# A change to a kernel

A Trainium2 kernel in raw Bass. Each change is traced through the code before it is run; then its result is given, and at the end why.

## The inputs

The reference program's inputs, by name, type and shape:

~~~text
L0_attn_x: float32 [8, 256, 128]
L0_attn_W_q: float32 [128, 128]
L0_attn_W_k: float32 [128, 128]
L0_attn_W_v: float32 [128, 128]
L0_attn_W_o: float32 [128, 128]
L0_ffn_gate_w: float32 [8, 128]
L0_ffn_shared_gate: float32 [256, 128]
L0_ffn_shared_up: float32 [256, 128]
L0_ffn_shared_down: float32 [128, 256]
L0_ffn_r_gate: float32 [8, 256, 128]
L0_ffn_r_up: float32 [8, 256, 128]
L0_ffn_r_down: float32 [8, 128, 256]
~~~

## The kernel

This version passes the check below. Parts that the changes do not touch are left out, as marked.

~~~python
from contextlib import ExitStack
import concourse.bass as bass
from concourse import mybir
from concourse.alu_op_type import AluOpType as ALU
import numpy as np
ACT = mybir.ActivationFunctionType
AX = mybir.AxisListType
F32 = mybir.dt.float32
BF16 = mybir.dt.bfloat16
I32 = mybir.dt.int32
U32 = mybir.dt.uint32
P = 128
D = 128
B, L = 8, 256
H, DH = 16, 8
F = 256
E = 8
N = B * L
TILES = N // P
CHUNK = 4
CHUNKS = TILES // CHUNK
SLOT_TILES = TILES + E - 1
LOAD = 4
LOADS = -(-SLOT_TILES // LOAD)
ROW = D + 1
EPS = 1e-5
KROWS = 64
MCOL = 6 * DH
QUADS = H // 4
def build(nc, x_in, wqkv_in, wo_in, wgate_in, shgu_in, shdn_in, rgu_in, rdn_in, tab_in, tabb_in, out):
    ctx = ExitStack()
    with ctx:
        def sb(name, shape, dt):
            return ctx.enter_context(nc.sbuf_tensor(name, shape, dt))
        def sem(name):
            return ctx.enter_context(nc.semaphore(name))
        def sems(name, n):
            return [sem(f"{name}{i}") for i in range(n)]
        x = sb("x", [P, TILES, D], F32)
        wqkv = sb("wqkv", [D, 3 * D], F32)
        wo = sb("wo", [D, D], F32)
        wgate = sb("wgate", [D, 32], F32)
        shgu = sb("shgu", [D, 2 * F], F32)
        shdn = sb("shdn", [P, 2, D], F32)
        rgu = sb("rgu", [D, E * 2 * F], F32)
        rdn = sb("rdn", [P, E * 2 * D], F32)
        tab = sb("tab", [P, TAB_COLS], F32)
        tabb = sb("tabb", [P, TABB_COLS], BF16)
        ident = tab[:, 0:P]
        cos = tab[:, P:P + 2 * DH].rearrange("p (t n) -> p t n", t=2)
        sin = tab[:, P + 2 * DH:P + 4 * DH].rearrange("p (t n) -> p t n", t=2)
        o = P + 4 * DH
        steps128 = tab[:, o:o + 16]
        before = tab[:, o + 16:o + 80].rearrange("p (e f) -> p e f", e=E)
        eminus8 = tab[:, o + 80:o + 88]
        tile_no = tab[:, o + 88:o + 88 + SLOT_TILES]
        token_no = tab[:, o + 88 + SLOT_TILES:o + 88 + SLOT_TILES + TILES]
# ... lines 58 to 83 left out
        slotf = sb("slotf", [P, TILES], F32)
        slot = sb("slot", [P, TILES], U32)
        ended = sb("ended", [1, SLOT_TILES, E], F32)
        expertf = sb("expertf", [1, SLOT_TILES], F32)
        expert = sb("expert", [1, SLOT_TILES], I32)
        xs = sb("xs", [P, TILES, ROW], F32)
        sgate = sb("sgate", [P, 2, 512], F32)
        sh = sb("sh", [P, 2, 2, 512], F32)
        xg = sb("xg", [P, SLOT_TILES, ROW], F32)
        spare = sb("spare", [P, SLOT_TILES], I32)
        xgT = sb("xgT", [P, 2, P], F32)
        rsg = sb("rsg", [P, 2, F], F32)
        rh = sb("rh", [P, 2, F], F32)
        rhT = sb("rhT", [P, 2, 2, P], F32)
        ys = sb("ys", [P, SLOT_TILES, D], F32)
        yg = xs[:, :, 0:D]
        xs_dram = nc.dram_tensor("xs_sorted", (SLOT_TILES * P, ROW), F32, kind="Internal").ap()
        xs_slots = xs_dram.rearrange("(j p) d -> p j d", p=P)
        y_dram = nc.dram_tensor("y_by_token", (N + SLOT_TILES * P, D), F32, kind="Internal").ap()
        stats2 = sb("stats2", [P, 2, 6], F32)
        meanvar2 = sb("meanvar2", [P, 2, 2, 2], F32)
        rstd2 = sb("rstd2", [P, 2, 2], F32)
        xn2 = sb("xn2", [P, 2, 2, D], F32)
        xnT2 = sb("xnT2", [D, 2, L], F32)
        rc = sb("rc", [P, 2, 2 * D], F32)
        rs = sb("rs", [P, 2, 2 * D], F32)
# ... lines 110 to 123 left out
        bank = [ctx.enter_context(nc.psum_tensor(f"bank{i}", [P, 512], F32)) for i in range(8)]
        work, sbank, stbank, pvbank = bank[0:2], bank[2:4], bank[4:7], bank[7]
        x_loaded = sems("x_loaded", CHUNKS)
        gate_loaded = sem("gate_loaded")
        tab_loaded, shw_loaded, rw_loaded, aw_loaded = (sem(n) for n in ("tab_loaded", "shw_loaded", "rw_loaded", "aw_loaded"))
        consts_set, slots_set, slots_cleared = sem("consts_set"), sem("slots_set"), sem("slots_cleared")
        ln_stats, ln_rstd, xn_ready = sem("ln_stats"), sem("ln_rstd"), sem("xn_ready")
        xT_filled, xT_copied = sem("xT_filled"), sem("xT_copied")
        lgT_filled, lgT_copied, lg_filled, lg_copied = (sem(n) for n in ("lgT_filled", "lgT_copied", "lg_filled", "lg_copied"))
        top_ready, tanh_ready, score_ready, onehot_ready = (sem(n) for n in ("top_ready", "tanh_ready", "score_ready", "onehot_ready"))
        rank_filled, slot_ready, xs_ready, scattered = (sem(n) for n in ("rank_filled", "slot_ready", "xs_ready", "scattered"))
        expert_ready = sem("expert_ready")
        sg_filled, su_filled, ssilu, sh_ready, sy_filled, sy_added = (sem(n) for n in ("sg_filled", "su_filled", "ssilu", "sh_ready", "sy_filled", "sy_added"))
        xg_loaded = sems("xg_loaded", LOADS)
        gT_filled, gT_copied, gu_filled, rsilu, rh_ready = (sem(n) for n in ("gT_filled", "gT_copied", "gu_filled", "rsilu", "rh_ready"))
        hT_filled, hT_copied, ry_filled, ys_ready = (sem(n) for n in ("hT_filled", "hT_copied", "ry_filled", "ys_ready"))
        y_scattered, y_loaded = sem("y_scattered"), sems("y_loaded", CHUNKS)
        ffn_added, out_stored = sem("ffn_added"), sem("out_stored")
        waited = sem("waited")
        dve_step, pool_step = sem("dve_step"), sem("pool_step")
        uses = ["back", "qa", "ka", "mb", "oT", "wo", "xT", "qb", "kb", "ma"]
        lag = dict(back=-1, qa=1, ka=1, mb=0, oT=-1, wo=-1, xT=3, qb=1, kb=1, ma=1)
        filled = {n: sem("filled_" + n) for n in uses + ["qkv0", "qkv1"]}
        emptied = {n: sem("emptied_" + n) for n in uses + ["qkv0", "qkv1"]}
        a_stats, a_rstd, a_xn = sem("a_stats"), sem("a_rstd"), sem("a_xn")
        roped, rotated, part1, rem_ready, part2, part3, vx_ready = (sem(n) for n in ("roped", "rotated", "part1", "rem_ready", "part2", "part3", "vx_ready"))
        s_filled, s_reduced, m_split = sem("s_filled"), sem("s_reduced"), sem("m_split")
        st_filled, exp_done, pv_done, pv_copied = sem("st_filled"), sem("exp_done"), sem("pv_done"), sem("pv_copied")
        o_ready = sem("o_ready")
        def wait_apart(eng, s, value):
            eng.wait_ge(s, value)
            if not isinstance(value, int):
                eng.sem_inc(waited, 1)
        class Steps:
            def __init__(self, eng, s):
                self.eng, self.s, self.n, self.moved = eng, s, 0, 0
            def link(self, ins):
                ins.then_inc(self.s, 1)
                self.n += 1
                wait_apart(self.eng, self.s, self.n + self.moved)
            def loop(self, i, start, step, body, per, turns):
                first = self.n
                self.moved = (i - start) * (per // step)
                body()
                assert self.n == first + per, self.n - first
                self.n, self.moved = first + per * turns, 0
        PAR = 2
        FIRST_LOOPED, END_LOOPED = 2, B - 3 - (B - 3 - 2) % PAR
        class Turn:
            def __init__(self, i, u, looped):
                self.i, self.u, self.v, self.looped = i, u, 1 - u, looped
                has = lambda k: looped or 0 <= i + k < B
                self.e, self.m, self.pr, self.nx, self.nx2, self.f = (has(k) for k in (0, 1, 2, 3, 4, -1))
            def early(self, late):
                c = None if self.looped else self.i - late - (B - CHUNKS + 1)
                return c if c is not None and 0 <= c < CHUNKS - 1 else None
            def from_(self, first):
                return self.looped or self.i >= first
        HH = H // 2
        EARLY_TURNED = ((0, 2), (0, 4), (1, 2))
        def st_bank(u, h):
            return (h + u) % 3
        def st_before(u, h):
            return next(d for d in range(1, H) if st_bank(u if d <= h else 1 - u, (h - d) % H) == st_bank(u, h))
        def attention(eng, turn, steps=None, per=0):
            for i in range(-3, FIRST_LOOPED):
                turn(Turn(i, i % PAR, False))
            with eng.Fori(FIRST_LOOPED // PAR, END_LOOPED // PAR) as w:
                i = w * PAR
                def body():
                    for k in range(PAR):
                        turn(Turn(i + k, k, True))
                if steps is None:
                    body()
                else:
                    steps.loop(i, FIRST_LOOPED, PAR, body, per, (END_LOOPED - FIRST_LOOPED) // PAR)
            for i in range(END_LOOPED, B + 1):
                turn(Turn(i, i % PAR, False))
        def routed(turn):
            for j in range(-1, SLOT_TILES + 1):
                turn(j, j % 2, lambda d, j=j: 0 <= j + d < SLOT_TILES)
        block = ctx.enter_context(nc.Block())
        @block.sync
        def _(sp):
            xv = x_in.rearrange("(c i p) d -> c p i d", p=P, i=CHUNK)
            sp.dma_start(x[:, 0:CHUNK, :], xv[0]).then_inc(x_loaded[0], 16)
            sp.dma_start(tab[:], tab_in).then_inc(tab_loaded, 16)
            sp.dma_start(tabb[:], tabb_in).then_inc(tab_loaded, 16)
            sp.dma_start(wgate[:], wgate_in).then_inc(gate_loaded, 16)
            for c in range(1, CHUNKS):
                sp.dma_start(x[:, c * CHUNK:(c + 1) * CHUNK, :], xv[c]).then_inc(x_loaded[c], 16)
            sp.dma_start(shgu[:], shgu_in).then_inc(shw_loaded, 16)
            sp.dma_start(shdn[:], shdn_in).then_inc(shw_loaded, 16)
            sp.wait_ge(slots_set, 1)
            sp.dma_start(xs_slots, xg[:]).then_inc(slots_cleared, 16)
            sp.dma_start(rgu[:], rgu_in).then_inc(rw_loaded, 16)
            sp.dma_start(rdn[:], rdn_in).then_inc(rw_loaded, 16)
            sp.dma_start(wqkv[:], wqkv_in).then_inc(aw_loaded, 16)
            sp.dma_start(wo[:], wo_in).then_inc(aw_loaded, 16)
            for n in range(2):
                sp.wait_ge(scattered, 16 * TILES * (n + 1))
                for k in range(LOADS):
                    j0, j1 = k * LOAD, min((k + 1) * LOAD, SLOT_TILES)
                    sp.dma_start(xg[:, j0:j1, :], xs_slots[:, j0:j1, :]).then_inc(xg_loaded[k], 16)
                if n == 0:
                    for k in range(LOADS):
                        sp.wait_ge(xg_loaded[k], 16)
                    sp.dma_start(xs_slots[:, :, D:ROW].bitcast(I32), spare[:].unsqueeze(2), allow_slow_non_contiguous=True).then_inc(slots_cleared, 16)
                sp.wait_ge(y_scattered, 16 * SLOT_TILES * (n + 1))
                yv = y_dram[0:N, :].rearrange("(c i p) d -> c p i d", p=P, i=CHUNK)
                for c in range(CHUNKS):
                    sp.dma_start(yg[:, c * CHUNK:(c + 1) * CHUNK, :], yv[c]).then_inc(y_loaded[c], 16)
            ov = out.rearrange("(c i p) d -> c p i d", p=P, i=CHUNK)
            for c in range(CHUNKS):
                sp.wait_ge(ffn_added, TILES + (c + 1) * CHUNK)
                sp.dma_start(ov[c], x[:, c * CHUNK:(c + 1) * CHUNK, :]).then_inc(out_stored, 16)
            sp.wait_ge(out_stored, 16 * CHUNKS)
        @block.gpsimd
        def _(pool):
            g = nc.gpsimd
            st = Steps(pool, pool_step)
            g.memset(neghalf[:], -0.5).then_inc(consts_set, 1)
            pool.wait_ge(consts_set, 1)
            def ffn_rstd(n, c):
                pool.wait_ge(ln_stats, n * CHUNKS + c + 1)
                s = slice(c * CHUNK, (c + 1) * CHUNK)
                st.link(g.tensor_scalar_add(rstd[:, s], meanvar[:, s, 1], EPS))
                g.tensor_tensor(rstd[:, s], rstd[:, s], neghalf[:, s], ALU.pow).then_inc(ln_rstd, 1)
            def scatter(n):
                pool.wait_ge(slot_ready, n + 1)
                pool.wait_ge(slots_cleared, 16 * (n + 1))
                for i in range(TILES):
                    pool.wait_ge(xs_ready, n * TILES + i + 1)
                    g.indirect_dma_start(
                        xs_dram, bass.IndirectOffsetOnAxis(ap=slot[:, i:i + 1], axis=0), xs[:, i, :], None,
                        bounds_check=SLOT_TILES * P - 1, oob_is_err=False).then_inc(scattered, 16)
            def scatter_results(n):
                for j in range(SLOT_TILES):
                    pool.wait_ge(xg_loaded[j // LOAD], 16 * (n + 1))
                    pool.wait_ge(ys_ready, n * SLOT_TILES + j + 1)
                    g.indirect_dma_start(
                        y_dram, bass.IndirectOffsetOnAxis(ap=xg[:, j, D:ROW].bitcast(U32), axis=0), ys[:, j, :], None,
                        bounds_check=N + SLOT_TILES * P - 1, oob_is_err=False).then_inc(y_scattered, 16)
            for c in range(CHUNKS):
                ffn_rstd(0, c)
            for u in range(2):
                g.memset(kT[u][:].bitcast(F32), 0.0).then_inc(consts_set, 1)
                g.memset(vx[u][:], 0.0).then_inc(consts_set, 1)
                g.memset(parts[u][:].bitcast(F32), 0.0).then_inc(consts_set, 1)
            pool.wait_ge(consts_set, 7)
            for u in range(2):
                v5 = vx[u][:].rearrange("p t (f s g) c -> p (t f) s g c", f=2, s=2)
                for s_ in range(2):
                    g.memset(v5[:, :, s_, :, 16 + s_:17 + s_], 1.0).then_inc(consts_set, 1)
                g.memset(parts[u][:, :, 1, :, MCOL:MCOL + 3], 1.0).then_inc(consts_set, 1)
            scatter(0)
            scatter_results(0)
            def turn(T):
                i, u, v = T.i, T.u, T.v
                def split_max(half):
                    w, h0, unit = (u, HH, 2 * i + 1) if half == 0 else (v, 0, 2 * i + 2)
                    wait_apart(pool, s_reduced, 8 * unit + 8)
                    m = negmax[:, w, :, h0:h0 + HH]
                    mc = [parts[w][:, :, 0, h0:h0 + HH, MCOL + k] for k in range(3)]
                    st.link(g.tensor_copy(mc[0], m))
                    st.link(g.tensor_tensor(mrem[:], m, mc[0], ALU.subtract))
                    st.link(g.tensor_copy(mc[1], mrem[:]))
                    g.tensor_tensor(mc[2], mrem[:], mc[1], ALU.subtract).then_inc(m_split, 1)
                def rotate(t):
                    if t == 0:
                        if T.from_(0):
                            wait_apart(pool, filled["mb"], i + 1)
                        g.memset(parts[u][:, :, 0, :, MCOL:MCOL + 3], 0.0)
                    wait_apart(pool, roped, 2 * (i + 2) + t + 1)
                    g.tensor_tensor(rot[:, t, :], rc[:, t, :], rs[:, t, :], ALU.add).then_inc(rotated, 1)
                def remainder(t):
                    wait_apart(pool, part1, 2 * (i + 2) + t + 1)
                    r3 = lambda a: a[:, t, :].rearrange("p (q h d) -> p (q h) d", q=2, h=H)
                    flat = parts[u][:, t].rearrange("p q h c -> p (q h) c")
                    g.tensor_tensor(r3(rem), r3(rot), flat[:, :, 2 * DH:3 * DH], ALU.subtract).then_inc(rem_ready, 1)
                def third(t):
                    wait_apart(pool, part2, 2 * (i + 2) + t + 1)
                    for q, at in ((0, 3), (1, 0)):
                        ins = g.tensor_tensor(
                            parts[u][:, t, q, :, at * DH:(at + 1) * DH], rem[:, t, q * D:(q + 1) * D].rearrange("p (h d) -> p h d", h=H),
                            parts[u][:, t, q, :, 5 * DH:6 * DH], ALU.subtract)
                    ins.then_inc(part3, 1)
                def values(t):
                    vs = vstage[:, v, t, :].rearrange("p (f s g d) -> p f s g d", f=2, s=2, g=4)
                    vd = vx[v][:, t].rearrange("p (f s g) c -> p f s g c", f=2, s=2)
                    for k in range(2):
                        ins = g.tensor_copy(vd[:, :, k, :, k * DH:(k + 1) * DH], vs[:, :, k])
                    if t == 1:
                        ins.then_inc(vx_ready, 1)
# ... lines 318 to 347 left out
        def _(act):
            a = nc.scalar
            def copy_chunk(n, c):
                act.wait_ge(xT_filled, n * CHUNKS + c + 1)
                a.copy(xnT[:, c * 512:(c + 1) * 512], bank[2 + c % 2][:]).then_inc(xT_copied, 1)
            def ffn(n):
                for c in range(CHUNKS - 1 if n else 0, CHUNKS):
                    copy_chunk(n, c)
                def silu(c):
                    act.wait_ge(sg_filled, n * CHUNKS + c + 1)
                    if n * CHUNKS + c:
                        act.wait_ge(sh_ready, n * CHUNKS + c)
                    for k in range(2):
                        ins = a.activation(sgate[:, k, :], bank[2 + k][:], ACT.Silu)
                        ins.then_inc(ssilu, 1)
                act.wait_ge(top_ready, n + 1)
                a.activation(tanh_half[:], top[:], ACT.Tanh, scale=0.5).then_inc(tanh_ready, 1)
                act.wait_ge(score_ready, n + 1)
                for i in range(TILES):
                    a.activation(xs[:, i, 0:D], xn[:, i, :], ACT.Copy, scale=score[:, i:i + 1]).then_inc(xs_ready, 1)
                    if i == 3:
                        silu(0)
                for c in range(1, CHUNKS):
                    silu(c)
                r = n * SLOT_TILES
                def copy_gT(j):
                    act.wait_ge(gT_filled, r + j + 1)
                    a.copy(xgT[:, j % 2, :], bank[j % 2][:, 0:P]).then_inc(gT_copied, 1)
                def turn(j, u, has):
                    if has(1):
                        act.wait_ge(gu_filled, r + j + 2)
                        if r + j + 1 >= 2:
                            act.wait_ge(rh_ready, r + j)
                        a.activation(rsg[:, 1 - u, :], bank[3 - u][:, 0:F], ACT.Silu).then_inc(rsilu, 1)
                    if has(3):
                        copy_gT(j + 3)
                    if has(0):
                        act.wait_ge(hT_filled, r + j + 1)
                        if r + j >= 2:
                            act.wait_ge(ry_filled, r + j - 1)
                        a.copy(rhT[:, u, :, :].rearrange("p k s -> p (k s)"), bank[4 + u][:, 0:2 * P]).then_inc(hT_copied, 1)
                copy_gT(0)
                copy_gT(1)
                routed(turn)
            def turn(T):
                i, u, v = T.i, T.u, T.v
                def exponentials(h):
                    act.wait_ge(st_filled, 16 * i + h + 1)
                    if T.from_(1) or h >= 8:
                        act.wait_ge(pv_done, 4 * i + (h // 4 - 1))
                    a.activation(probs[:, h % 8, :], stbank[st_bank(u, h)][:], ACT.Exp, scale=float(DH) ** -0.5).then_inc(exp_done, 1)
                def copy_keys(half):
                    name = ("ka", "kb")[half]
                    act.wait_ge(filled[name], i + 2)
                    src = work[uses.index(name) % 2][:].bitcast(BF16).rearrange("p (r s) -> p r s", r=4)
                    for k in range(2):
                        ins = a.copy(kT[v][64 * k:64 * k + 64, 4 * half:4 * half + 4, k, :], src[64 * k:64 * k + 64])
                    ins.then_inc(emptied[name], 1)
                def part(t, rows, src, into, ready, done):
                    act.wait_ge(ready, 2 * (i + 2) + t + 1)
                    if ready is rotated and T.from_(0):
                        act.wait_ge(filled["mb"], i + 1)
                    for q in range(2):
                        part_of = src[:, t, q * D:(q + 1) * D].rearrange("p (h d) -> p h d", h=H)
                        dst = parts[u][:, t, q, :, 0:MCOL].rearrange("p h (s d) -> p h s d", s=6)[:, :, into[q], :]
                        ins = a.copy(dst, part_of.unsqueeze(2).to_broadcast([P, H, rows, DH]))
                    ins.then_inc(done, 1)
                first = lambda t: part(t, 3, rot, (slice(0, 6, 2), slice(1, 4)), rotated, part1)
                second = lambda t: part(t, 2, rem, (slice(1, 6, 4), slice(4, 6)), rem_ready, part2)
                for half in range(2):
                    for s_ in range(HH):
                        if T.e:
                            exponentials(HH * half + s_)
                        if (half, s_) == (0, 1) and T.f:
                            act.wait_ge(pv_done, 4 * i)
                            a.copy(pvs[:].rearrange("p f s -> p (f s)"), pvbank[:]).then_inc(pv_copied, 1)
                        if (half, s_) == (1, 2) and T.f:
                            act.wait_ge(filled["oT"], i)
                            a.copy(oT[:], work[0][:, 0:L]).then_inc(emptied["oT"], 1)
                        if (half, s_) == (1, 7) and T.nx:
                            act.wait_ge(filled["xT"], i + 4)
                            a.copy(xnT2[:, v, :], work[0][:, 0:L]).then_inc(emptied["xT"], 1)
                        if not T.looped and i == B and (half, s_) in EARLY_TURNED:
                            copy_chunk(1, EARLY_TURNED.index((half, s_)))
                            if half:
                                a.activation(table_use[:, 2:3], neghalf[:, 0:1], ACT.Tanh)
                        if half and T.pr:
                            if s_ < 2:
                                first(s_)
                            if s_ in (3, 4):
                                second(s_ - 3)
                    if T.m:
                        copy_keys(half)
            act.wait_ge(consts_set, 1)
            a.activation(table_use[:, 0:1], neghalf[:, 0:1], ACT.Tanh)
            ffn(0)
# ... lines 444 to 447 left out
        def _(dve):
            v_ = nc.vector
            st = Steps(dve, dve_step)
            def normalise(o_, x_, mv, r_):
                return v_.tensor_scalar(o_, x_, mv, r_, ALU.subtract, ALU.mult)
            def moments(n, c):
                if n == 0:
                    dve.wait_ge(x_loaded[c], 16)
                else:
                    dve.wait_ge(emptied["wo"], 2 * c + 2)
                for i in range(c * CHUNK, (c + 1) * CHUNK):
                    ins = v_.bn_stats(stats[:, i, :], x[:, i, :])
                st.link(ins)
                for i in range(c * CHUNK, (c + 1) * CHUNK):
                    ins = v_.bn_aggr(meanvar[:, i, :], stats[:, i, :])
                ins.then_inc(ln_stats, 1)
            def normalise_chunk(n, c):
                dve.wait_ge(ln_rstd, n * CHUNKS + c + 1)
                for i in range(c * CHUNK, (c + 1) * CHUNK):
                    ins = normalise(xn[:, i, :], x[:, i, :], meanvar[:, i, 0:1], rstd[:, i:i + 1])
                    ins.then_inc(xn_ready, 1)
            def ffn(n):
# ... lines 470 to 474 left out
                normalise_chunk(n, CHUNKS - 1)
                dve.wait_ge(lgT_filled, n + 1)
                v_.tensor_copy(lgT[:], bank[7][:]).then_inc(lgT_copied, 1)
                dve.wait_ge(lg_filled, n + 1)
                src = bank[0][:].rearrange("p (c g k) -> p g c k", c=4, g=4)[:, :, :, 0:E]
                st.link(v_.tensor_copy(lg[:].rearrange("p (g c) e -> p g c e", g=4), src))
                lg_all = lambda a_: a_[:].unsqueeze(2).to_broadcast([P, TILES, E])
                v_.tensor_reduce(top[:], lg[:], AX.X, ALU.max).then_inc(top_ready, 1)
                dve.wait_ge(top_ready, n + 1)
                st.link(v_.tensor_tensor(is_top[:], lg[:], lg_all(top), ALU.is_equal))
                em8 = eminus8.unsqueeze(1).to_broadcast([P, TILES, E])
# ... lines 486 to 488 left out
                v_.tensor_copy(onehotb[:], onehot[:]).then_inc(onehot_ready, 1)
                dve.wait_ge(tanh_ready, n + 1)
                v_.tensor_scalar(score[:], tanh_half[:], 0.5, 0.5, ALU.mult, ALU.add).then_inc(score_ready, 1)
                def shared_hidden(c):
                    k0 = n * CHUNKS + c
                    dve.wait_ge(ssilu, 2 * k0 + 2)
                    if k0 >= 2:
                        dve.wait_ge(sy_filled, k0 - 1)
                    for k in range(2):
                        dve.wait_ge(su_filled, 2 * k0 + k + 1)
                        ins = v_.tensor_tensor(sh[:, c % 2, k, :], sgate[:, k, :], bank[4 + k][:], ALU.mult)
                    ins.then_inc(sh_ready, 1)
                def shared_add(c):
                    dve.wait_ge(sy_filled, n * CHUNKS + c + 1)
                    s = slice(c * CHUNK, (c + 1) * CHUNK)
                    xc = x[:, s, :].rearrange("p i d -> p (i d)")
                    v_.scalar_tensor_tensor(out=xc, in0=bank[6][:], scalar=0.5, in1=xc, op0=ALU.mult, op1=ALU.add).then_inc(sy_added, 1)
                dve.wait_ge(rank_filled, n + 1)
                rank = bank[7][:, 0:(TILES + 1) * E].rearrange("p (i e) -> p i e", e=E)
                st.link(v_.tensor_tensor(over[:], rank[:, TILES, :].unsqueeze(2).to_broadcast([P, E, 16]),
                                         steps128.unsqueeze(1).to_broadcast([P, E, 16]), ALU.is_gt))
                st.link(v_.tensor_reduce(etiles[:], over[:], AX.X, ALU.add))
                st.link(v_.tensor_tensor(etb[:], before, etiles[:].unsqueeze(1).to_broadcast([P, E, E]), ALU.mult))
                st.link(v_.tensor_reduce(estart128[:], etb[:], AX.X, ALU.add))
                st.link(v_.tensor_tensor(slot8[:], rank[:, 0:TILES, :], estart128[:].unsqueeze(1).to_broadcast([P, TILES, E]), ALU.add))
                st.link(v_.tensor_tensor(slot8[:], slot8[:], onehot[:], ALU.mult))
                st.link(v_.tensor_reduce(slotf[:], slot8[:], AX.X, ALU.add))
                v_.tensor_copy(slot[:], slotf[:]).then_inc(slot_ready, 1)
                st.link(v_.scalar_tensor_tensor(out=eend[:], in0=estart128[:], scalar=1.0 / P, in1=etiles[:], op0=ALU.mult, op1=ALU.add))
                st.link(v_.tensor_tensor(ended[:], eend[0:1, :].unsqueeze(1).to_broadcast([1, SLOT_TILES, E]),
                                         tile_no[0:1, :].unsqueeze(2).to_broadcast([1, SLOT_TILES, E]), ALU.is_le))
                st.link(v_.tensor_reduce(expertf[:], ended[:], AX.X, ALU.add))
                st.link(v_.tensor_scalar(expertf[:], expertf[:], float(E - 1), None, ALU.min))
                v_.tensor_copy(expert[:], expertf[:]).then_inc(expert_ready, 1)
                shared_hidden(0)
                for c in range(1, CHUNKS):
                    shared_add(c - 1)
                    shared_hidden(c)
                shared_add(CHUNKS - 1)
                r = n * SLOT_TILES
                def turn(j, u, has):
                    if has(1):
                        dve.wait_ge(rsilu, r + j + 2)
                        if r + j >= 1:
                            dve.wait_ge(hT_filled, r + j)
                        v_.tensor_tensor(rh[:, 1 - u, :], rsg[:, 1 - u, :], bank[3 - u][:, F:2 * F], ALU.mult).then_inc(rh_ready, 1)
                    if has(-1):
                        dve.wait_ge(ry_filled, r + j)
                        v_.tensor_copy(ys[:, j - 1, :], bank[6 + (1 - u)][:, 0:D]).then_inc(ys_ready, 1)
                routed(turn)
                if n:
                    add_experts(n, 0, TILES)
            def add_experts(n, i0, i1):
                if i0 == 0:
                    dve.wait_ge(sy_added, CHUNKS * (n + 1))
                while i0 < i1:
                    i = min(i1, (i0 // CHUNK + 1) * CHUNK)
                    dve.wait_ge(y_loaded[i0 // CHUNK], 16 * (n + 1))
                    v_.scalar_tensor_tensor(out=x[:, i0:i, :], in0=yg[:, i0:i, :], scalar=0.5, in1=x[:, i0:i, :],
                                            op0=ALU.mult, op1=ALU.add).then_inc(ffn_added, i - i0)
                    i0 = i
            def turn(T):
                i, u, v = T.i, T.u, T.v
                def copy_queries(name):
                    w, seq = (u, i) if name == "mb" else (v, i + 1)
                    h0 = 0 if name[1] == "a" else 4
                    dve.wait_ge(filled[name], seq + 1)
                    v_.tensor_copy(qT[w][:, h0:h0 + 4, :].rearrange("p r s -> p (r s)"),
                                   work[uses.index(name) % 2][:].bitcast(BF16)).then_inc(emptied[name], 1)
                def maxima(half, k):
                    w, h0, unit = (u, HH, 2 * i + 1) if half == 0 else (v, 0, 2 * i + 2)
                    dve.wait_ge(s_filled, 8 * unit + k + 1)
                    pair, t = k // 2, k % 2
                    v_.tensor_reduce(negmax[:, w, t, h0 + 2 * pair:h0 + 2 * pair + 2], sbank[k % 2][:].rearrange("p (a s) -> p a s", a=2),
                                     AX.X, ALU.max, negate=True).then_inc(s_reduced, 1)
                def rope(t):
                    name = f"qkv{t}"
                    dve.wait_ge(filled[name], i + 3)
                    if T.from_(-1):
                        dve.wait_ge(rotated, 2 * (i + 1) + t + 1)
                    qk = sbank[t][:, 0:2 * D]
                    heads = lambda a_: a_.rearrange("p (h d) -> p h d", d=DH)
# ... lines 571 to 577 left out
                    if T.from_(0):
                        dve.wait_ge(vx_ready, i + 1)
                    v_.tensor_copy(vstage[:, u, t, :], sbank[t][:, 2 * D:3 * D]).then_inc(emptied[name], 1)
                def tile(t, w=1):
                    return x[:, bass.ds(t, w), :].rearrange("p a d -> p (a d)")
                if not T.looped and i < 0:
                    add_experts(0, *((0, 4), (4, 10), (10, 16))[i + 3])
                def moments_of(k, w):
                    dve.wait_ge(ffn_added, 2 * (i + k) + 2)
                    for t in range(2):
                        ins = v_.bn_stats(stats2[:, t, :], tile(2 * (i + k) + t))
                    st.link(ins)
                    for t in range(2):
                        ins = v_.bn_aggr(meanvar2[:, w, t, :], stats2[:, t, :])
                    ins.then_inc(a_stats, 1)
                if not T.looped and i == -3:
                    moments_of(3, v)
                def divide():
                    dve.wait_ge(filled["back"], i)
                    bk = work[uses.index("back") % 2][:]
                    st.link(v_.reciprocal(rden[:], bk.rearrange("p (x c) -> p x c", x=16)[:, :, 16:18]))
                    bk = bk.rearrange("p (x g c) -> p x g c", x=4, g=4)
                    ov = oatt[:].rearrange("p t (f s g d) -> p (t f) s g d", f=2, s=2, g=4)
                    rv = rden[:].rearrange("p (x g) s -> p x g s", x=4)
                    for k in range(2):
                        ins = v_.tensor_tensor(ov[:, :, k], bk[:, :, :, k * DH:(k + 1) * DH],
                                               rv[:, :, :, k].unsqueeze(3).to_broadcast([P, 4, 4, DH]), ALU.mult)
                    ins.then_inc(emptied["back"], 1)
                for half in range(2):
                    for s_ in range(HH):
# ... lines 608 to 611 left out
                        if (half, s_) == (1, 2) and T.nx:
                            dve.wait_ge(a_rstd, i + 4)
                            for t in range(2):
                                ins = normalise(xn2[:, v, t, :], tile(2 * (i + 3) + t), meanvar2[:, v, t, 0:1], rstd2[:, v, t:t + 1])
                                ins.then_inc(a_xn, 1)
                        if (half, s_) == (1, 6) and T.f:
                            dve.wait_ge(filled["wo"], i)
                            v_.tensor_tensor(tile(2 * (i - 1), 2), work[1][:, 0:L], tile(2 * (i - 1), 2), ALU.add).then_inc(emptied["wo"], 1)
                    if T.m:
# ... lines 621 to 637 left out
            moments(0, 0)
            dve.wait_ge(tab_loaded, 32)
            v_.tensor_copy(xg[:, :, D].bitcast(I32), spare_no).then_inc(slots_set, 1)
            v_.tensor_copy(spare[:], spare_no)
# ... lines 642 to 646 left out
        def _(pe):
            t_ = nc.tensor
            def mm(o_, l, r, start=True, stop=True, **k):
                return t_.matmul(o_, l, r, start=start, stop=stop, **k)
            def turn_chunk(n, c):
                pe.wait_ge(xn_ready, (n * CHUNKS + c + 1) * CHUNK)
                if c >= 2:
                    pe.wait_ge(xT_copied, n * CHUNKS + c - 1)
                for i in range(CHUNK):
                    ins = t_.transpose(bank[2 + c % 2][:, i * P:(i + 1) * P], xn[:, c * CHUNK + i, :], ident)
                ins.then_inc(xT_filled, 1)
            def logits(n, c):
                if n == 0 and c == 0:
                    pe.wait_ge(gate_loaded, 16)
                pe.wait_ge(xT_copied, n * CHUNKS + c + 1)
                return mm(bank[7][32 * c:32 * c + 32, :], wgate[:], xnT[:, c * 512:(c + 1) * 512])
            def ffn(n):
# ... lines 664 to 678 left out
                def shared_gate(c, halves=range(2)):
                    k0 = n * CHUNKS + c
                    if k0:
                        pe.wait_ge(ssilu, 2 * k0)
                    for k in halves:
                        ins = mm(bank[2 + k][:], shgu[:, k * P:(k + 1) * P], xnT[:, c * 512:(c + 1) * 512])
                    if k:
                        ins.then_inc(sg_filled, 1)
                def shared_up(c):
                    k0 = n * CHUNKS + c
                    if k0:
                        pe.wait_ge(sh_ready, k0)
                    for k in range(2):
                        mm(bank[4 + k][:], shgu[:, F + k * P:F + (k + 1) * P], xnT[:, c * 512:(c + 1) * 512]).then_inc(su_filled, 1)
                def shared_down(c):
                    k0 = n * CHUNKS + c
                    pe.wait_ge(sh_ready, k0 + 1)
                    if k0:
                        pe.wait_ge(sy_added, k0)
                    for i in range(CHUNK):
                        for k in range(2):
                            ins = mm(bank[6][:, i * P:(i + 1) * P], sh[:, c % 2, k, i * P:(i + 1) * P], shdn[:, k, :],
                                     start=(k == 0), stop=(k == 1))
                    ins.then_inc(sy_filled, 1)
# ... lines 703 to 705 left out
                pe.wait_ge(onehot_ready, n + 1)
                rank = bank[7][:, 0:(TILES + 1) * E]
                oh = onehotb[:]
                mm(rank[:, 0:TILES * E], upper, oh.rearrange("p i e -> p (i e)"), stop=False, skip_group_check=True)
                for i in range(TILES):
                    w = TILES - i
                    ins = mm(rank[:, (i + 1) * E:].rearrange("p (i e) -> p i e", e=E), onesb,
                             oh[:, i:i + 1, :].to_broadcast([P, w, E]), start=False, stop=(i == TILES - 1), skip_group_check=True)
                ins.then_inc(rank_filled, 1)
                shared_gate(0, [1])
                shared_up(0)
                for c in range(1, CHUNKS):
                    shared_gate(c)
                    shared_down(c - 1)
                    shared_up(c)
                    if c == 2:
                        pe.wait_ge(expert_ready, n + 1)
                        pe.load(expert_regs, expert[0:1, :])
                        experts = [t_.snap(r_, min_val=0, max_val=E - 1) for r_ in expert_regs]
                shared_down(CHUNKS - 1)
                r = n * SLOT_TILES
                if n == 0:
                    pe.wait_ge(rw_loaded, 32)
                def turn_g(j):
                    if j % LOAD == 0 or j < 2:
                        pe.wait_ge(xg_loaded[j // LOAD], 16 * (n + 1))
                    if r + j >= 2:
                        pe.wait_ge(gT_copied, r + j - 1)
                    t_.transpose(bank[j % 2][:, 0:P], xg[:, j, 0:D], ident).then_inc(gT_filled, 1)
                def turn(j, u, has):
                    if has(1):
                        pe.wait_ge(gT_copied, r + j + 2)
                        if r + j >= 1:
                            pe.wait_ge(rh_ready, r + j)
                        mm(bank[3 - u][:], xgT[:, 1 - u, :], rgu[:, bass.ds(experts[j + 1] * (2 * F), 2 * F)]).then_inc(gu_filled, 1)
                    if has(3):
                        turn_g(j + 3)
                    if has(0):
                        pe.wait_ge(rh_ready, r + j + 1)
                        for k in range(2):
                            ins = t_.transpose(bank[4 + u][:, k * P:(k + 1) * P], rh[:, u, k * P:(k + 1) * P], ident)
                        ins.then_inc(hT_filled, 1)
                    if has(-1):
                        v = 1 - u
                        pe.wait_ge(hT_copied, r + j)
                        if r + j >= 3:
                            pe.wait_ge(ys_ready, r + j - 2)
                        for k in range(2):
                            ins = mm(bank[6 + v][:, 0:D], rhT[:, v, k, :], rdn[:, bass.ds(experts[j - 1] * (2 * D) + k * D, D)], start=(k == 0), stop=(k == 1))
                        ins.then_inc(ry_filled, 1)
                turn_g(0)
                turn_g(1)
                routed(turn)
            def turn(T):
                i, u, v = T.i, T.u, T.v
                def work_bank(name):
                    at = uses.index(name)
                    for back in range(2, 3 * len(uses), 2):
                        before_ = uses[(at - back) % len(uses)]
                        seq = i - (back - at + len(uses) - 1) // len(uses) + lag[before_]
                        if T.looped or 0 <= seq < B:
                            pe.wait_ge(emptied[before_], seq + 1)
                            break
                    return work[at % 2]
                def turn_parts(name):
                    w = u if name == "mb" else v
                    q, h0 = int(name[0] == "k"), 0 if name[1] == "a" else HH
                    to = work_bank(name)[:].bitcast(BF16)
                    for pair in range(4):
                        for t in range(2):
                            h = h0 + 2 * pair
                            at = (2 * pair + t) * P
                            ins = t_.transpose(to[:, at:at + P], parts[w][:, t, q, h:h + 2, :].rearrange("p a c -> p (a c)"), identb)
                    ins.then_inc(filled[name], 1)
                def scores(half, k):
                    w, h0, unit = (u, 4, 2 * i + 1) if half == 0 else (v, 0, 2 * i + 2)
                    if k == 0:
                        for name in (("qb", "kb"), ("qa", "ka"))[half]:
                            pe.wait_ge(emptied[name], i + 1 + half)
                    if k < 2 and half and T.pr:
                        pe.wait_ge(emptied[f"qkv{k}"], i + 3)
                    elif k >= 2 or half == 0 or T.from_(0):
                        pe.wait_ge(s_reduced, 8 * unit + (k - 1))
                    pair, t = k // 2, k % 2
                    mm(sbank[k % 2][:], qT[w][:, h0 + pair, t * P:(t + 1) * P],
                       kT[w][:, h0 + pair, :, :].rearrange("p a s -> p (a s)")).then_inc(s_filled, 1)
                def scores_t(h):
                    if h % HH == 0:
                        pe.wait_ge(emptied[("ma", "mb")[h // HH]], i + 1)
                    back = st_before(u, h)
                    if T.from_(1) or h >= back:
                        pe.wait_ge(exp_done, 16 * i + (h - back + 1))
                    for k in range(2):
                        ins = mm(stbank[st_bank(u, h)][:, k * L:(k + 1) * L], kT[u][:, h // 2, h % 2, k * P:(k + 1) * P], qT[u][:, h // 2, :])
                    ins.then_inc(st_filled, 1)
# ... lines 801 to 814 left out
                def project(t):
                    if t == 0:
                        pe.wait_ge(emptied["xT"], i + 3)
                    if T.e:
                        pe.wait_ge(s_reduced, 16 * (i + 1))
                    mm(sbank[t][:, 0:3 * D], xnT2[:, u, t * P:(t + 1) * P], wqkv[:]).then_inc(filled[f"qkv{t}"], 1)
                for half in range(2):
                    for s_ in range(HH):
# ... lines 823 to 849 left out
                        if (half, s_) == (1, 6) and T.nx:
                            w = work_bank("xT")
                            pe.wait_ge(a_xn, 2 * (i + 3) + 2)
                            for t in range(2):
                                ins = t_.transpose(w[:, t * P:(t + 1) * P], xn2[:, v, t, :], ident)
                            ins.then_inc(filled["xT"], 1)
                    if T.m:
# ... lines 857 to 863 left out
                            values(2 * half + 1, 1)
                    if (T.m if half else T.e):
                        pe.wait_ge(m_split, 2 * i + half + 2)
                        turn_parts(("mb", "ma")[half])
                    if T.e and half:
                        values(2 * half + 1, 1)
                    if half == 0 and T.pr:
                        project(0)
                        project(1)
            expert_regs = [pe.alloc_register(f"expert{k}") for k in range(SLOT_TILES)]
            ffn(0)
            pe.wait_ge(aw_loaded, 32)
            for s_ in (gT_copied, rh_ready, hT_copied, ys_ready):
                pe.wait_ge(s_, SLOT_TILES)
            attention(pe, turn)
            ffn(1)
TAB_COLS = P + 4 * DH + 88 + 2 * SLOT_TILES + TILES
TABB_COLS = 3 * P
def tables():
    f = np.float32
    freqs = np.exp((-np.log(10000.0)).astype(f) * np.arange(0, DH, 2, dtype=f) / f(DH)).astype(f)
    angle = (np.arange(L, dtype=f)[:, None] * freqs).astype(f)
    by_tile = lambda a: a.reshape(2, P, DH).transpose(1, 0, 2).reshape(P, 2 * DH)
    cos = by_tile(np.repeat(np.cos(angle), 2, axis=1))
    sin = by_tile(np.stack([-np.sin(angle), np.sin(angle)], axis=-1))
    row = lambda a: np.tile(np.asarray(a, f).reshape(1, -1), (P, 1))
# ... lines 890 to 894 left out
def kernel(L0_attn_x, L0_attn_W_q, L0_attn_W_k, L0_attn_W_v, L0_attn_W_o, L0_ffn_gate_w, L0_ffn_shared_gate,
# ... lines 896 to 918 left out
    aps = [nc.dram_tensor("in_" + k, v.shape, mybir.dt.from_np(v.dtype), kind="ExternalInput").ap() for k, v in arrays.items()]
    out = nc.dram_tensor("out_x", (N, D), F32, kind="ExternalOutput").ap()
# ... lines 921 to 924 left out
~~~

## The check

Each version is built for the chip and then run in the instruction-level simulator with its race detector on. The run must end, and the outputs must be finite and agree with the reference within bounds. A version can fail by a data race, a semaphore race, a deadlock, NaN or inf, wrong values, a read of memory that it has not written, or a refusal by the build. The simulator fills memory that was never written with NaN and refuses most reads of bytes that still belong to an earlier tile.

## Change 1, to the kernel above

~~~diff
--- before.py
+++ after.py
@@ -22,6 +22,7 @@
 SLOT_TILES = TILES + E - 1
 LOAD = 4
 LOADS = -(-SLOT_TILES // LOAD)
+WEIGHTS = 4
 ROW = D + 1
 EPS = 1e-5
 KROWS = 64
@@ -42,7 +43,7 @@
         wgate = sb("wgate", [D, 32], F32)
         shgu = sb("shgu", [D, 2 * F], F32)
         shdn = sb("shdn", [P, 2, D], F32)
-        rgu = sb("rgu", [D, E * 2 * F], F32)
+        rgu = sb("rgu", [D, WEIGHTS, 2 * F], F32)
         rdn = sb("rdn", [P, E * 2 * D], F32)
         tab = sb("tab", [P, TAB_COLS], F32)
         tabb = sb("tabb", [P, TABB_COLS], BF16)
@@ -93,8 +94,7 @@
         spare = sb("spare", [P, SLOT_TILES], I32)
         xgT = sb("xgT", [P, 2, P], F32)
         rsg = sb("rsg", [P, 2, F], F32)
-        rh = sb("rh", [P, 2, F], F32)
-        rhT = sb("rhT", [P, 2, 2, P], F32)
+        rhT = sb("rhT", [P, 2, F], F32)
         ys = sb("ys", [P, SLOT_TILES, D], F32)
         yg = xs[:, :, 0:D]
         xs_dram = nc.dram_tensor("xs_sorted", (SLOT_TILES * P, ROW), F32, kind="Internal").ap()
@@ -135,8 +135,10 @@
         expert_ready = sem("expert_ready")
         sg_filled, su_filled, ssilu, sh_ready, sy_filled, sy_added = (sem(n) for n in ("sg_filled", "su_filled", "ssilu", "sh_ready", "sy_filled", "sy_added"))
         xg_loaded = sems("xg_loaded", LOADS)
-        gT_filled, gT_copied, gu_filled, rsilu, rh_ready = (sem(n) for n in ("gT_filled", "gT_copied", "gu_filled", "rsilu", "rh_ready"))
-        hT_filled, hT_copied, ry_filled, ys_ready = (sem(n) for n in ("hT_filled", "hT_copied", "ry_filled", "ys_ready"))
+        gT_filled, gT_copied, g_filled, up_filled, rsilu, hT_ready = (
+            sem(n) for n in ("gT_filled", "gT_copied", "g_filled", "up_filled", "rsilu", "hT_ready"))
+        ry_filled, ys_ready = sem("ry_filled"), sem("ys_ready")
+        gu_loaded = sems("gu_loaded", WEIGHTS)
         y_scattered, y_loaded = sem("y_scattered"), sems("y_loaded", CHUNKS)
         ffn_added, out_stored = sem("ffn_added"), sem("out_stored")
         waited = sem("waited")
@@ -216,11 +218,21 @@
             sp.dma_start(shdn[:], shdn_in).then_inc(shw_loaded, 16)
             sp.wait_ge(slots_set, 1)
             sp.dma_start(xs_slots, xg[:]).then_inc(slots_cleared, 16)
-            sp.dma_start(rgu[:], rgu_in).then_inc(rw_loaded, 16)
             sp.dma_start(rdn[:], rdn_in).then_inc(rw_loaded, 16)
             sp.dma_start(wqkv[:], wqkv_in).then_inc(aw_loaded, 16)
             sp.dma_start(wo[:], wo_in).then_inc(aw_loaded, 16)
+            expert_regs = [sp.alloc_register(f"sp_expert{k}") for k in range(SLOT_TILES)]
             for n in range(2):
+                sp.wait_ge(expert_ready, n + 1)
+                sp.load(expert_regs, expert[0:1, :])
+                experts = [nc.sync.snap(r_, min_val=0, max_val=E - 1) for r_ in expert_regs]
+                def load_gate_up(j):
+                    g = n * SLOT_TILES + j
+                    if g >= WEIGHTS:
+                        sp.wait_ge(up_filled, g - WEIGHTS + 1)
+                    sp.dma_start(rgu[:, g % WEIGHTS, :], rgu_in[:, bass.ds(experts[j] * (2 * F), 2 * F)]).then_inc(gu_loaded[g % WEIGHTS], 16)
+                for j in range(WEIGHTS):
+                    load_gate_up(j)
                 sp.wait_ge(scattered, 16 * TILES * (n + 1))
                 for k in range(LOADS):
                     j0, j1 = k * LOAD, min((k + 1) * LOAD, SLOT_TILES)
@@ -229,6 +241,8 @@
                     for k in range(LOADS):
                         sp.wait_ge(xg_loaded[k], 16)
                     sp.dma_start(xs_slots[:, :, D:ROW].bitcast(I32), spare[:].unsqueeze(2), allow_slow_non_contiguous=True).then_inc(slots_cleared, 16)
+                for j in range(WEIGHTS, SLOT_TILES):
+                    load_gate_up(j)
                 sp.wait_ge(y_scattered, 16 * SLOT_TILES * (n + 1))
                 yv = y_dram[0:N, :].rearrange("(c i p) d -> c p i d", p=P, i=CHUNK)
                 for c in range(CHUNKS):
@@ -266,6 +280,7 @@
                         bounds_check=N + SLOT_TILES * P - 1, oob_is_err=False).then_inc(y_scattered, 16)
             for c in range(CHUNKS):
                 ffn_rstd(0, c)
+            scatter(0)
             for u in range(2):
                 g.memset(kT[u][:].bitcast(F32), 0.0).then_inc(consts_set, 1)
                 g.memset(vx[u][:], 0.0).then_inc(consts_set, 1)
@@ -276,7 +291,6 @@
                 for s_ in range(2):
                     g.memset(v5[:, :, s_, :, 16 + s_:17 + s_], 1.0).then_inc(consts_set, 1)
                 g.memset(parts[u][:, :, 1, :, MCOL:MCOL + 3], 1.0).then_inc(consts_set, 1)
-            scatter(0)
             scatter_results(0)
             def turn(T):
                 i, u, v = T.i, T.u, T.v
@@ -375,17 +389,12 @@
                     a.copy(xgT[:, j % 2, :], bank[j % 2][:, 0:P]).then_inc(gT_copied, 1)
                 def turn(j, u, has):
                     if has(1):
-                        act.wait_ge(gu_filled, r + j + 2)
+                        act.wait_ge(g_filled, r + j + 2)
                         if r + j + 1 >= 2:
-                            act.wait_ge(rh_ready, r + j)
+                            act.wait_ge(hT_ready, r + j)
                         a.activation(rsg[:, 1 - u, :], bank[3 - u][:, 0:F], ACT.Silu).then_inc(rsilu, 1)
                     if has(3):
                         copy_gT(j + 3)
-                    if has(0):
-                        act.wait_ge(hT_filled, r + j + 1)
-                        if r + j >= 2:
-                            act.wait_ge(ry_filled, r + j - 1)
-                        a.copy(rhT[:, u, :, :].rearrange("p k s -> p (k s)"), bank[4 + u][:, 0:2 * P]).then_inc(hT_copied, 1)
                 copy_gT(0)
                 copy_gT(1)
                 routed(turn)
@@ -529,9 +538,10 @@
                 def turn(j, u, has):
                     if has(1):
                         dve.wait_ge(rsilu, r + j + 2)
+                        dve.wait_ge(up_filled, r + j + 2)
                         if r + j >= 1:
-                            dve.wait_ge(hT_filled, r + j)
-                        v_.tensor_tensor(rh[:, 1 - u, :], rsg[:, 1 - u, :], bank[3 - u][:, F:2 * F], ALU.mult).then_inc(rh_ready, 1)
+                            dve.wait_ge(ry_filled, r + j)
+                        v_.tensor_tensor(rhT[:, 1 - u, :], rsg[:, 1 - u, :], bank[5 - u][:, 0:F], ALU.mult).then_inc(hT_ready, 1)
                     if has(-1):
                         dve.wait_ge(ry_filled, r + j)
                         v_.tensor_copy(ys[:, j - 1, :], bank[6 + (1 - u)][:, 0:D]).then_inc(ys_ready, 1)
@@ -725,7 +735,7 @@
                 shared_down(CHUNKS - 1)
                 r = n * SLOT_TILES
                 if n == 0:
-                    pe.wait_ge(rw_loaded, 32)
+                    pe.wait_ge(rw_loaded, 16)
                 def turn_g(j):
                     if j % LOAD == 0 or j < 2:
                         pe.wait_ge(xg_loaded[j // LOAD], 16 * (n + 1))
@@ -736,22 +746,22 @@
                     if has(1):
                         pe.wait_ge(gT_copied, r + j + 2)
                         if r + j >= 1:
-                            pe.wait_ge(rh_ready, r + j)
-                        mm(bank[3 - u][:], xgT[:, 1 - u, :], rgu[:, bass.ds(experts[j + 1] * (2 * F), 2 * F)]).then_inc(gu_filled, 1)
+                            pe.wait_ge(hT_ready, r + j)
+                        g = r + j + 1
+                        pe.wait_ge(gu_loaded[g % WEIGHTS], 16 * (g // WEIGHTS + 1))
+                        for k in range(4):
+                            ins = mm(bank[3 - u + k // 2 * 2][:, k % 2 * P:(k % 2 + 1) * P], rgu[:, g % WEIGHTS, k * P:(k + 1) * P], xgT[:, 1 - u, :])
+                            if k == 1:
+                                ins.then_inc(g_filled, 1)
+                        ins.then_inc(up_filled, 1)
                     if has(3):
                         turn_g(j + 3)
                     if has(0):
-                        pe.wait_ge(rh_ready, r + j + 1)
+                        pe.wait_ge(hT_ready, r + j + 1)
+                        if r + j >= 2:
+                            pe.wait_ge(ys_ready, r + j - 1)
                         for k in range(2):
-                            ins = t_.transpose(bank[4 + u][:, k * P:(k + 1) * P], rh[:, u, k * P:(k + 1) * P], ident)
-                        ins.then_inc(hT_filled, 1)
-                    if has(-1):
-                        v = 1 - u
-                        pe.wait_ge(hT_copied, r + j)
-                        if r + j >= 3:
-                            pe.wait_ge(ys_ready, r + j - 2)
-                        for k in range(2):
-                            ins = mm(bank[6 + v][:, 0:D], rhT[:, v, k, :], rdn[:, bass.ds(experts[j - 1] * (2 * D) + k * D, D)], start=(k == 0), stop=(k == 1))
+                            ins = mm(bank[6 + u][:, 0:D], rhT[:, u, k * P:(k + 1) * P], rdn[:, bass.ds(experts[j] * (2 * D) + k * D, D)], start=(k == 0), stop=(k == 1))
                         ins.then_inc(ry_filled, 1)
                 turn_g(0)
                 turn_g(1)
@@ -873,7 +883,7 @@
             expert_regs = [pe.alloc_register(f"expert{k}") for k in range(SLOT_TILES)]
             ffn(0)
             pe.wait_ge(aw_loaded, 32)
-            for s_ in (gT_copied, rh_ready, hT_copied, ys_ready):
+            for s_ in (gT_copied, hT_ready, ys_ready):
                 pe.wait_ge(s_, SLOT_TILES)
             attention(pe, turn)
             ffn(1)
~~~

### Trace

1. Hunks in diff order.
 - `WEIGHTS = 4` is added. `rgu` goes from `[D, 4096]` to `[D, 4, 512]` F32. `rh` goes and `rhT` becomes `[P, 2, 256]`.
 - Semaphores `gu_filled, rh_ready, hT_filled, hT_copied` go; `g_filled, up_filled, hT_ready` and `gu_loaded[0..3]` come.
 - SP: the whole-`rgu` load goes. SP reads `expert` into 23 registers and streams one expert's gate and up weights per slot tile.
 - Pool: `scatter(0)` moves above the kT, vx and parts memsets.
 - ACT: Silu waits `g_filled`; the `rhT` copy goes.
 - DVE: the product reads bank `5 - u` and writes `rhT`.
 - PE: `rw_loaded` threshold is 16; four matmuls write banks 2 to 5; the transposes go; down moves to turn j; the final waits change.

2. Space and semaphores. `rgu` falls from 16 to 8 KiB per partition and `rh` frees 2 KiB; nothing grows. Semaphores rise by three (9 names become 8 plus 4), from about a hundred against the 256 on the core, of which some are reserved. Both close.

3. Values. Item j+1 has parity 1-u, where `u = j % 2`. `bank[3 - u + k // 2 * 2]` gives bank 3-u for k=0,1 (columns 0:128, 128:256) and bank 5-u for k=2,3. With lhsT `rgu[:, slot, k*P:(k+1)*P]` and rhs `xgT`, the result is `[f, token]`: gate f chunks for k=0,1 and up chunks for k=2,3, matching the old `0:F` and `F:2*F`. DVE's product is therefore already transposed. The down matmul takes `rhT[:, u, k*P:(k+1)*P]` as `[f, token]` against rows of chunk k in `rdn`; the orientation equals that of the old transposed copy. Each of the four matmuls has start and stop. The second start in a bank clears bits only, not data, as the Trainium skill's PSUM page states, and neither half accumulates. Values hold.

4. The weight ring. Load g waits `up_filled >= g - 3`, so item g-4 has finished all four matmuls. PE waits `16 * (g // 4 + 1)` on `gu_loaded[g % 4]`. g=0: 16. g=4: SP waits `up_filled` 1, PE waits 32 on slot 0. g=22: slot 2 has loads 2,6,10,14,18,22, six, threshold 96. g=23 (n=1, j=0): slot 3 has 3,7,11,15,19,23, threshold 96. g=45: slot 1, twelve loads, threshold 192. Can two loads in flight fill one count? Load g+4 needs `up_filled >= g+1`, which PE raises only after its wait for load g passed. One load in flight per semaphore, as the Trainium skill's DMA page asks.

5. SP progress. For n=0 SP waits `expert_ready` 1, issues loads 0 to 3, then waits `scattered`. Everything DVE needs before `expert_ready` (x, tab, gate and shared weights) is issued earlier on SP, as is the clearing store. After the xg loads and the `spare` store it issues loads 4 to 22; each needs only an earlier item. For n=1, loads 23 to 26 need `up_filled` 20 to 23, met by the end of n=0. `y_scattered` comes after all loads, and Pool's result scatters need `ys_ready` and `xg_loaded` only. No cycle.

6. `expert` bytes. DVE writes them before `expert_ready`. May DVE rewrite them in ffn(1) while SP still reads? SP's register load precedes its weight DMAs; those reach PE through `gu_loaded`, and DVE waits `up_filled` before finishing ffn(0). The rewrite comes later. The source `rgu_in[:, bass.ds(...)]` is `[128, 512]`, as is the destination, with experts bounded 0 to 7. The exact register cost of SP's dynamic addresses is not visible; PE's 23 registers and expressions are comparable but do not prove it.

7. `xgT` reuse looks weakest. ACT now waits only `g_filled >= r+j+2`, then `copy_gT(j + 3)` overwrites slot `(j+3)%2`, which up matmuls k=2,3 of item j+1 may still read. Does anything hold the copy? `act.wait_ge(gT_filled, r + j + 1)` becomes `r+j+4` for argument j+3, so transpose j+3 must be complete. PE issues it in `turn_g(j + 3)` after the four matmuls in the same turn. The Trainium skill's TensorE page states that matmuls start and complete in program order, and a transpose is a matmul. For j=-1, copy 2 waits `gT_filled` 3, behind item 0's k=3. j=10 and j=19 have the same order. Closed by that wait.

8. Other buffers.
 - `rsg`: ACT for item j+1 waits `hT_ready >= r+j`, so DVE finished item j-1 of that parity.
 - `rhT`: DVE for item j+1 waits `ry_filled >= r+j`, so down of j-1 is done.
 - Banks 2/3 and 4/5: PE waits `hT_ready >= r+j`. DVE's product of j-1 follows `rsilu`, so both ACT's and DVE's reads ended.
 - Banks 6/7: PE item j waits `ys_ready >= r+j-1`, so item j-2 was copied.

9. First items. Bank 2 or 3 was last read by ACT `silu(3)`, ahead of `copy_gT(0)` on ACT, whose FIFO queue gives PE's `gT_copied` wait that order. Is bank 4 free now that it is written earlier than the old transposes? `shared_down(3)` waits `sh_ready` for all chunks first, so DVE's reads of 4 and 5 ended. Bank 6 was read by `shared_add(3)`, bank 7 by rank arithmetic; both precede item 0's product on DVE, and PE waits `hT_ready >= r+1` before down. Concurrent ACT and PE after k=1 touch banks 3-u and 5-u, different banks.

10. Cycles in the routed loop. PE turn j waits `hT_ready` j+1: DVE makes it in turn j-1 from `rsilu` and `up_filled` of item j, produced in turn j-1, and from `ry_filled` of item j-2, already down. `ys_ready` for j-2 is DVE's next act in that turn. At j=22 down 22 runs; at j=23 DVE copies item 22. 23 of each per pass. Before attention PE waits `hT_ready` and `ys_ready` at 23, covering ACT's reads too.

11. Pool move. `scatter(0)` keeps its waits on `slot_ready`, `slots_cleared` and `xs_ready`; those producers need only the first `consts_set`, in the printed lines. The `consts_set` 7 wait still guards the 1.0 memsets, and the zero memsets that it covers precede `scatter_results(0)`, whose completion gates `y_loaded` and the first `add_experts`. Waiters in left-out lines, and any left-out use of the old names, cannot be checked.

12. `rw_loaded` now has one DMA, 16, matching PE's wait before any `rdn` read.

13. Forecast: no fault found on printed lines. The riskiest access is the `xgT` overwrite after only half the matmuls, closed by the `gT_filled` wait on the later transpose. The residual doubt is SP's dynamic source address and its registers at the build, plus the left-out lines.

Verdict before the run: it passes the check (chance of passing: 86 in 100).

### Result

The version passed the check. It also gave the right result on a Trainium2 chip.

## Why change 1 passed

A near version was refused by the build:

~~~text
AssertionError: a register-held lhsT / LDWEIGHTS address is not supported with float32 operands
  line 752, in ffn: routed(turn)
  line 204, in routed: turn(j, j % 2, lambda d, j=j: 0 <= j + d < SLOT_TILES)
  line 737, in turn: ins = mm(bank[3 - u][:, k * P:(k + 1) * P], rgu[:, bass.ds(experts[j + 1] * (2 * F) + k * P, P)], xgT[:, 1 - u, :])
  line 646, in mm: return t_.matmul(o_, l, r, start=start, stop=stop, **k)
~~~

From that version to this one (the hunks that bear on the fault; 5 others are left out):

~~~diff
--- before.py
+++ after.py
@@ -43,5 +44,5 @@
         shgu = sb("shgu", [D, 2 * F], F32)
         shdn = sb("shdn", [P, 2, D], F32)
-        rgu = sb("rgu", [D, E * 2 * F], F32)
+        rgu = sb("rgu", [D, WEIGHTS, 2 * F], F32)
         rdn = sb("rdn", [P, E * 2 * D], F32)
         tab = sb("tab", [P, TAB_COLS], F32)
@@ -217,9 +219,19 @@
             sp.wait_ge(slots_set, 1)
             sp.dma_start(xs_slots, xg[:]).then_inc(slots_cleared, 16)
-            sp.dma_start(rgu[:], rgu_in).then_inc(rw_loaded, 16)
             sp.dma_start(rdn[:], rdn_in).then_inc(rw_loaded, 16)
             sp.dma_start(wqkv[:], wqkv_in).then_inc(aw_loaded, 16)
             sp.dma_start(wo[:], wo_in).then_inc(aw_loaded, 16)
+            expert_regs = [sp.alloc_register(f"sp_expert{k}") for k in range(SLOT_TILES)]
             for n in range(2):
+                sp.wait_ge(expert_ready, n + 1)
+                sp.load(expert_regs, expert[0:1, :])
+                experts = [nc.sync.snap(r_, min_val=0, max_val=E - 1) for r_ in expert_regs]
+                def load_gate_up(j):
+                    g = n * SLOT_TILES + j
+                    if g >= WEIGHTS:
+                        sp.wait_ge(up_filled, g - WEIGHTS + 1)
+                    sp.dma_start(rgu[:, g % WEIGHTS, :], rgu_in[:, bass.ds(experts[j] * (2 * F), 2 * F)]).then_inc(gu_loaded[g % WEIGHTS], 16)
+                for j in range(WEIGHTS):
+                    load_gate_up(j)
                 sp.wait_ge(scattered, 16 * TILES * (n + 1))
                 for k in range(LOADS):
@@ -734,6 +748,8 @@
                         if r + j >= 1:
                             pe.wait_ge(hT_ready, r + j)
+                        g = r + j + 1
+                        pe.wait_ge(gu_loaded[g % WEIGHTS], 16 * (g // WEIGHTS + 1))
                         for k in range(4):
-                            ins = mm(bank[3 - u][:, k * P:(k + 1) * P], rgu[:, bass.ds(experts[j + 1] * (2 * F) + k * P, P)], xgT[:, 1 - u, :])
+                            ins = mm(bank[3 - u + k // 2 * 2][:, k % 2 * P:(k % 2 + 1) * P], rgu[:, g % WEIGHTS, k * P:(k + 1) * P], xgT[:, 1 - u, :])
                             if k == 1:
                                 ins.then_inc(g_filled, 1)
~~~

The change swaps the operands of the gate and up matmul, and there it could most easily have broken. In the kernel before it, `rgu[:, bass.ds(experts[j + 1] * (2 * F), 2 * F)]` was the moving operand and the stationary one was `xgT[:, 1 - u, :]`, at an address fixed at build. To get the product already transposed, the weights become `lhsT`.

The near version kept the register there: `rgu[:, bass.ds(experts[j + 1] * (2 * F) + k * P, P)]`, float32. The message quotes that line and gives the rule: a register-held `lhsT` address is not supported with float32 operands. The rule comes from the message.

This version writes `rgu[:, g % WEIGHTS, k * P:(k + 1) * P]`, where `g` and `k` are Python integers. The expert choice moves into SP's DMA source, `rgu_in[:, bass.ds(experts[j] * (2 * F), 2 * F)]`. The register left in the down matmul selects `rdn`, the moving operand.

The ring this needs holds through `sp.wait_ge(up_filled, g - WEIGHTS + 1)` before a slot is refilled and `pe.wait_ge(gu_loaded[g % WEIGHTS], 16 * (g // WEIGHTS + 1))` before it is read.

The trace in hindsight. The forecast was right. Step 4 decided the ring, and its counts recompute: item 22 waits for 96, item 23 for 96, item 45 for 192. Step 7 closed the `xgT` overwrite by the `gT_filled` wait.

Step 3 named `rgu[:, slot, k*P:(k+1)*P]` as lhs and checked its orientation, but never asked whether a stationary float32 address may come from a register, the point that separates the two versions. Step 6's doubt about SP's registers and dynamic source address is settled by the pass. Step 11 leaned on left-out lines for other uses of the old names; the build accepts them.

To carry over. When a change makes indexed float32 weights the stationary operand of a matmul, check that the address is fixed at build; if a DMA then does the runtime selection into a ring, check the refill wait and the per-slot load count.
